# A change to a kernel

A Trainium2 kernel in raw Bass. Each change is traced through the code before it is run; then its result is given, and at the end why.

## The inputs

From the reference program:

~~~python
kernel_name = 'mk_metaformer_d1_conv_nhwc512_r4_fe1062'
_drawn_inputs = setup_inputs
def setup_inputs(seed: int=0):
    np.random.seed(seed)
    _w = jnp.asarray
    def _rec_inputs():
        import jax
        import jax.numpy as jnp
        _gk = jax.random.key(seed)
        x = -0.000125 + 0.9999 * jax.random.normal(jax.random.fold_in(_gk, 1), (16, 16, 16, 128), jnp.float32)
        return x
    x = _rec_inputs()
    def _L0_conv_setup():
        import jax, jax.numpy as jnp
        import numpy as np
        B, H, W, C = (16, 16, 16, 128)
        DIM, VDIM = (64, 64)
        key = jax.random.key(seed)
        ks = jax.random.split(key, 5)
        s = 0.02
        return {'x': jax.random.normal(ks[0], (B, H, W, C), jnp.float32), 'Wq': jax.random.normal(ks[1], (C, DIM), jnp.float32) * s, 'bq': jnp.zeros((DIM,), jnp.float32), 'Wk': jax.random.normal(ks[2], (C, VDIM), jnp.float32) * s, 'bk': jnp.zeros((VDIM,), jnp.float32), 'Wv': jax.random.normal(ks[3], (C, VDIM), jnp.float32) * s, 'bv': jnp.zeros((VDIM,), jnp.float32), 'Wr': jax.random.normal(ks[4], (DIM, C), jnp.float32) * s, 'br': jnp.zeros((C,), jnp.float32)}
    _L0_conv_all = _L0_conv_setup()
    _L0_conv_in = {k: v for k, v in _L0_conv_all.items() if k in ('Wq', 'bq', 'Wk', 'bk', 'Wv', 'bv', 'Wr', 'br')}
    del _L0_conv_all
    def _L0_ffn_setup():
        import jax, jax.numpy as jnp
        import numpy as np
        NUM_EXPERTS = 8
        TOP_K = 2
        key = jax.random.key(seed)
        ks = jax.random.split(key, 6)
        B, S, D, F, E = (2, 512, 128, 384, NUM_EXPERTS)
        scale = 0.02
        return {'x': jax.random.normal(ks[0], (B, S, D), dtype=jnp.float32), 'Wg': jax.random.normal(ks[1], (D, E), dtype=jnp.float32) * scale, 'W1': jax.random.normal(ks[2], (E, D, F), dtype=jnp.float32) * scale, 'W2': jax.random.normal(ks[3], (E, F, D), dtype=jnp.float32) * scale, 'W3': jax.random.normal(ks[4], (E, D, F), dtype=jnp.float32) * scale, 'b3': jax.random.normal(ks[5], (E, F), dtype=jnp.float32) * scale}
    _L0_ffn_all = _L0_ffn_setup()
    _L0_ffn_in = {k: v for k, v in _L0_ffn_all.items() if k in ('Wg', 'W1', 'W2', 'W3', 'b3')}
    del _L0_ffn_all
    return {'x': x, 'L0_conv_Wq': _L0_conv_in['Wq'], 'L0_conv_bq': _L0_conv_in['bq'], 'L0_conv_Wk': _L0_conv_in['Wk'], 'L0_conv_bk': _L0_conv_in['bk'], 'L0_conv_Wv': _L0_conv_in['Wv'], 'L0_conv_bv': _L0_conv_in['bv'], 'L0_conv_Wr': _L0_conv_in['Wr'], 'L0_conv_br': _L0_conv_in['br'], 'L0_ffn_Wg': _L0_ffn_in['Wg'], 'L0_ffn_W1': _L0_ffn_in['W1'], 'L0_ffn_W2': _L0_ffn_in['W2'], 'L0_ffn_W3': _L0_ffn_in['W3'], 'L0_ffn_b3': _L0_ffn_in['b3']}
def setup_inputs(seed=0):
    import zlib
    import numpy as np
    out = dict(_drawn_inputs(seed))
    spreads = {'L0_conv_bq': (0.0, 0.8),
     'L0_conv_bk': (0.0, 0.8),
     'L0_conv_bv': (0.0, 0.8),
     'L0_conv_br': (0.0, 0.1)}
    factors = {'L0_conv_Wq': 8.0,
     'L0_conv_Wk': 8.0,
     'L0_conv_Wv': 8.0,
     'L0_conv_Wr': 8.0,
     'L0_ffn_Wg': 8.0,
     'L0_ffn_W1': 7.884,
     'L0_ffn_W2': 7.832,
     'L0_ffn_W3': 7.863,
     'L0_ffn_b3': 8.0}
    for name, (base, spread) in spreads.items():
        noise = np.random.default_rng([zlib.crc32(name.encode()), seed]).standard_normal(out[name].shape)
        drawn = base * np.exp(spread * noise) if base else spread * noise
        out[name] = jnp.asarray(drawn.astype(out[name].dtype))
    for name, factor in factors.items():
        out[name] = (out[name] * factor).astype(out[name].dtype)
    return out
~~~

## The kernel

This version passes the check below. Parts that the changes do not touch are left out, as marked.

~~~python
from contextlib import ExitStack
import concourse.bass as bass
from concourse import mybir
F32 = mybir.dt.float32
F32R = mybir.dt.float32r
BF16 = mybir.dt.bfloat16
I32 = mybir.dt.int32
U32 = mybir.dt.uint32
ALU = mybir.AluOpType
ACT = mybir.ActivationFunctionType
AX = mybir.AxisListType
P = 128
LN_C_EPS = 1e-6
LN_T_EPS = 1e-5
def ds(start, size):
    return slice(start, start + size) if isinstance(start, int) else bass.ds(start, size)
class Step:
    def __init__(self, pair, offset):
        self.pair, self.offset = pair, offset
        self.par = offset % 2
        self.half = pair + offset // 2
        self.n = pair * 2 + offset
    def shift(self, k):
        return Step(self.pair, self.offset + k)
class Slot:
    def __init__(self, n, ring, tiles):
        self.n, self.size, self.tiles = n, ring, tiles
        self.par = n % 2
        self.ring = n % ring
        self.round = n // ring
    def shift(self, k):
        return Slot(self.n + k, self.size, self.tiles)
    def has(self, k):
        return 0 <= self.n + k < self.tiles
def build(nc, x, Wq, bq, Wk, bk, Wv, bv, Wr, br, Wg, W1, W2, W3, b3, out):
    B, H, W, C = x.shape
    TOK = B * H * W
    NT = TOK // P
    DIM = Wq.shape[1]
    VDIM = Wk.shape[1]
    E, _, F = W1.shape
    TPU = 4
    NU = NT // TPU
    IMG = H * W
    K = 2
# ... lines 46 to 48 left out
    NS = (K * TOK + E * (P - 1)) // P
    SPARE = NS - K * TOK // P
    LOADED_FIRST = 3
# ... lines 52 to 56 left out
    FIRST_STEP = 4
    FINAL = 38
    PHASES = ((2, 0, 16), (4, 16, 32), (6, 32, 48), (7, 48, NS))
    PADS_BEHIND = 47
    MOST = max(end - first for _, first, end in PHASES)
    ROW = P + 2
    RING = 16
# ... lines 64 to 67 left out
    for unit, _, end in PHASES[:-1]:
# ... lines 69 to 73 left out
    with ExitStack() as ctx:
        def sb(name, shape, dt=F32):
            return ctx.enter_context(nc.sbuf_tensor(name, shape, dt))
        def sem(name):
            return ctx.enter_context(nc.semaphore(name))
        bank = [ctx.enter_context(nc.psum_tensor(f"bank{i}", [P, 512], F32)) for i in range(8)]
        ident = sb("ident", [P, P])
        earlier = sb("earlier", [P, P], BF16)
        all_ones = sb("all_ones", [P, P], BF16)
        iota_e = sb("iota_e", [P, E])
        iota_ei = sb("iota_ei", [P, E], I32)
        region_i = sb("region_i", [P, E], I32)
        region = sb("region", [P, E])
        dest_ids = sb("dest_ids", [P, NT, K], I32)
        slot_ids = sb("slot_ids", [1, NS])
# ... lines 89 to 97 stand in the diff
        bkv = sb("bkv", [P, 1])
        wq = sb("wq", [P, DIM])
        bq_col = sb("bq_col", [DIM, 1])
        wr = sb("wr", [DIM, CE])
# ... lines 102 to 107 left out
        ones_row = sb("ones_row", [P, P], F32R)
        wq_t = sb("wq_t", [DIM, C])
        wqr = sb("wqr", [P, CE])
        bq_wide = sb("bq_wide", [DIM, P])
# ... lines 112 to 115 left out
        w_up = sb("w_up", [P, E, 2, 2, F], F32R)
        x_all = sb("x_all", [P, NT, C])
        x1_all = x_all
# ... lines 119 to 125 left out
        shift = sb("shift", [P, 2, TPU])
# ... lines 127 to 137 left out
        row_buf = [sb(f"row_buf{i}", [P, TPU, K, ROW]) for i in range(2)]
# ... lines 139 to 172 left out
        ring_up = sb("ring_up", [1, RING])
        ring_upi = sb("ring_upi", [1, RING], I32)
# ... lines 175 to 178 left out
        mean_of, wr_t, br_wide, br_col = xs[0][:, 0:P], xs[1][:, 0:DIM], xs[2][:, 0:P], xs[3][:, 0:1]
        xs_hi = [sb(f"xs_hi{i}", [P, P], F32R) for i in range(2)]
        xs_lo = [sb(f"xs_lo{i}", [P, P], F32R) for i in range(2)]
        act_rows = [sb(f"act_rows{i}", [P, F]) for i in range(2)]
        act_t = [sb(f"act_t{i}", [P, F]) for i in range(2)]
        UC = TPU * C
        both = sb("both", [P, NU * K * UC])
        w_raw = both[:, 0:E * 2 * F].rearrange("p (e j f) -> p e j f", e=E, j=2)
        ys = [sb(f"ys{i}", [P, P]) for i in range(RESULTS)]
        assert E * 2 * F <= NU * K * UC
        second = [both[:, (u * K + 1) * UC:(u * K + 1) * UC + F] for u in range(4)]
        silu_h = second[0:2]
        pool_consts = sem("pool_consts")
        dve_consts = sem("dve_consts")
        kv_in = sem("kv_in")
        small_in = sem("small_in")
# ... lines 195 to 203 stand in the diff
        wq_t_ps = sem("wq_t_ps")
        wq_t_sb = sem("wq_t_sb")
        wqr_ps = sem("wqr_ps")
# ... lines 207 to 211 left out
        proj_in = sem("proj_in")
# ... lines 213 to 223 left out
        pk_ps = sem("pk_ps")
        pk_sb = sem("pk_sb")
# ... lines 226 to 252 left out
        bq_wide_ready = sem("bq_wide_ready")
# ... lines 254 to 258 left out
        pool_steps = sem("pool_steps")
# ... lines 260 to 273 left out
        h_ps = sem("h_ps")
        g_ps = sem("g_ps")
# ... lines 276 to 282 left out
        y_in = [[sem(f"y_in{i}_{k}") for k in range(K)] for i in range(LAST_RING)]
# ... lines 284 to 286 left out
        POOL_CONSTS = 8
        RANK = 2 * CE
        COUNTS = 2 * CE
        EXPERT_LOADS = 16 * 2
        SCATTERS = K * TPU
        block = ctx.enter_context(nc.Block())
        def at_least(eng, semaphore, value):
            if not (isinstance(value, int) and value <= 0):
                eng.wait_ge(semaphore, value)
# ... lines 296 to 299 left out
        def exists(u):
            return 0 <= u.n < NU
        def has_norms(m):
            return 0 <= m.n < NU + 3
# ... lines 304 to 313 left out
        def slot_of_turn(i, k):
            n = TURNS.get(i.n, {}).get(k)
            return None if n is None else Slot(n, RING, NS)
# ... lines 317 to 320 left out
        def h_of(s):
            return bank[0 if spare(s) else 5][:, 0:F]
        def g_of(s):
            return bank[1 if spare(s) else 6][:, 0:F]
        def act_t_of(s):
            return bank[2 if spare(s) else 7][:, 0:F]
# ... lines 327 to 333 stand in the diff
        def pad_region(eng, e):
            n_rows = eng.value_load(count_i[0:1, e:e + 1], min_val=0, max_val=TOK)
            eng.dma_start(sorted_rows[ds(n_rows + e * REGION, P), :], pad_rows[:, e, :]).then_inc(pads_in, 16)
        @block.sync
        def _(sp):
            def load_x(u):
                at_least(sp, x_in[u.par], u.half * 16)
                sp.dma_start(x_all[:, ds(u.n * TPU, TPU), :].rearrange("p (b s) c -> p b (s c)", s=2),
                             x_tok[:, ds(u.n * 2, 2), :]).then_inc(x_in[u.par], 16)
            load_x(Step(0, 0))
            for dst, src in ((wkv[:, 0:VDIM], Wk), (wkv[:, VDIM:P], Wv),
                             (bkv[0:VDIM, :], bk.unsqueeze(1)), (bkv[VDIM:P, :], bv.unsqueeze(1))):
                sp.dma_start(dst, src).then_inc(kv_in, 16)
            for u in range(1, 4):
                load_x(Step(0, u))
            def load_experts_of(first, last, done):
                sp.dma_start(w_raw[:, first:last, 0, :], W1[first:last].rearrange("e c f -> c e f")).then_inc(done, 16)
                sp.dma_start(w_raw[:, first:last, 1, :], W3[first:last].rearrange("e c f -> c e f")).then_inc(done, 16)
            sp.dma_start(b3_in8[:], b3).then_inc(b3_in, 16)
            load_experts_of(0, LOADED_FIRST, early_in)
            for u in range(4, NU):
                load_x(Step(0, u))
            load_experts_of(LOADED_FIRST, E, late_in)
            for k in range(KF):
                sp.dma_start(w_down[:, :, k * C:(k + 1) * C],
                             W2[:, k * P:(k + 1) * P, :].rearrange("e p d -> p e d")).then_inc(down_in, 16)
            sp.wait_ge(pool_consts, POOL_CONSTS)
# ... lines 361 to 371 stand in the diff
                        if p == len(PHASES) - 1:
                            sp.wait_ge(pads_in, 16 * (E + SPARE))
                        sp.wait_ge(table_ready, p + 1)
                        wait_scattered(sp, Step(0, unit - 1))
                        wait_scattered(sp, Step(0, unit))
                at_least(sp, y_out[s.ring], s.round * 16)
                row = sp.value_load(slot_row[0:1, s.n:s.n + 1], min_val=0, max_val=E * REGION + (SPARE - 1) * P)
                sp.dma_start(xs[s.ring][:], sorted_rows[ds(row, P), :]).then_inc(xs_in[s.ring], 16)
            for n in range(NS):
                load_rows(Slot(n, RING, NS))
                if n == PADS_BEHIND:
                    sp.wait_ge(count_ready, 1)
                    for e in range(E):
                        pad_region(sp, e)
# ... lines 386 to 393 left out
            sp.wait_ge(half_table, 1)
            for b in range(RING):
                count = sp.value_load(first_half[0:1, b:b + 1], min_val=16, max_val=16 * ((NS + RING - 1) // RING))
                wait_in_front(sp, waited_sp, (y_out[b], count))
            load_half(0)
            for b in range(RING):
                sp.wait_ge(y_out[b], 16 * ((NS - b + RING - 1) // RING))
            load_half(1)
        @block.tensor
        def _(pe):
            def transpose_wq():
                pe.wait_ge(proj_in, 16 * 3)
                nc.tensor.transpose(bank[7][0:DIM, 0:P], wq[:], ident[:]).then_inc(wq_t_ps, 1)
            def weights_product():
                pe.wait_ge(wq_t_sb, 1)
                pe.wait_ge(wr_logits_sb, 2)
                nc.tensor.matmul(bank[3][:, 0:CE], wq_t[:], wr[:], start=True, stop=True).then_inc(wqr_ps, 1)
                pe.wait_ge(bq_wide_ready, 1)
                nc.tensor.matmul(bank[3][:, CE:2 * CE], bq_wide[:], wr[:], start=True, stop=True).then_inc(wqr_ps, 1)
            def transpose_wr():
# ... lines 414 to 419 stand in the diff
                pe.wait_ge(wr_t_sb, 1)
                nc.tensor.matmul(bank[3][0:DIM, 2 * CE:2 * CE + E], wr_t, wg_mid[:],
                                 start=True, stop=True).then_inc(wr_logits_ps, 1)
                pe.wait_ge(br_wide_ready, 1)
                nc.tensor.matmul(bank[3][:, 2 * CE + E:2 * CE + 2 * E], br_wide, wg_mid[:],
                                 start=True, stop=True).then_inc(wr_logits_ps, 1)
            def transpose_xn(u):
                pe.wait_ge(xn_ready, u.n + 1)
                at_least(pe, exp_done, u.n)
                for t in range(TPU):
                    last = nc.tensor.transpose(bank[0][:, t * P:(t + 1) * P], xn[u.par][:, t, :], ident[:])
# ... lines 431 to 481 left out
            def count_rows(p):
                pe.wait_ge(rows_ready, PHASES[p][0] + 1)
                pe.wait_ge(mix_sb, min(PHASES[p][0] + 2, NU))
                nc.tensor.matmul(bank[1][:, COUNTS:COUNTS + E], all_ones[:], seen[:],
                                 start=True, stop=True).then_inc(counts_ps, 1)
            def rank(u):
# ... lines 488 to 492 left out
                nc.tensor.matmul(o.rearrange("p (t e) -> p t e", e=E), all_ones[:],
                                 seen[:].unsqueeze(1).broadcast_to([P, TPU, E]), start=False, stop=False)
                for t in range(TPU - 1):
                    rest = TPU - 1 - t
                    last = nc.tensor.matmul(o[:, (t + 1) * E:TPU * E].rearrange("p (t e) -> p t e", e=E), all_ones[:],
# ... lines 498 to 503 stand in the diff
                                     all_ones[:].unsqueeze(1).broadcast_to([P, 4, P]), start=True, stop=True)
            def transpose_rows(s):
                if s.n == FINAL + 1:
                    pe.wait_ge(place_steps, 3 * NU)
                pe.wait_ge(xs_in[s.ring], 16 * s.round + 16)
                nc.tensor.transpose(rows_t_of(s), xs[s.ring][:, 0:P], ident[:]).then_inc(xst_ps, 1)
            def up(s, j, e):
                w = [w_up[:, ds(e, 1), j, half, :].rearrange("p a f -> p (a f)") for half in range(2)]
# ... lines 512 to 522 stand in the diff
                if s.n > FINAL:
                    pe.wait_ge(act_ready, s.n + 1)
                elif s.n == 0:
# ... lines 526 to 528 left out
                for k in range(KF):
                    last = nc.tensor.transpose(act_t_of(s)[:, k * P:(k + 1) * P],
                                               act_rows[s.par][:, k * P:(k + 1) * P], ident[:])
                last.then_inc(actt_ps, 1)
            def down(s, e):
                if s.n >= FINAL - 1:
                    pe.wait_ge(act_t_ready, s.n + 1)
                at_least(pe, y_sb, s.n)
# ... lines 537 to 542 left out
            def load_experts(p):
                _, first, end = PHASES[p]
                pe.wait_ge(table_ready, p + 1)
                _, values = nc.values_load_multi_w_load_instructions(
                    slot_expert[0:1, first:end], engines=(mybir.EngineType.PE,), min_val=0, max_val=E - 1,
# ... lines 548 to 553 left out
            def turn(s):
                if s is None:
                    return
# ... lines 557 to 563 stand in the diff
                    down(s.shift(-3), experts[s.n - 3])
                if s.has(0):
                    pe.wait_ge(xs_lo_ready, s.n + 1)
                if s.has(1):
                    transpose_rows(s.shift(1))
                if s.has(0):
# ... lines 570 to 572 left out
                    up(s, 0, experts[s.n])
                    if 0 < s.n <= FINAL:
                        pe.wait_ge(act_ready, s.n)
# ... lines 576 to 581 stand in the diff
                if exists(old):
                    rank(old)
                if exists(new):
                    logits_of_x(new)
                for p, (unit, _, _) in enumerate(PHASES[:-1]):
                    if i.n - 2 == unit:
                        load_experts(p)
                turn(slot_of_turn(i, 1))
                if exists(i):
                    weigh_tokens(i)
                if i.n == -2:
# ... lines 593 to 606 stand in the diff
                    attend(i)
# ... lines 608 to 622 stand in the diff
            for n in range(FINAL, NS + 3):
                if n == PHASES[-1][1]:
                    load_experts(len(PHASES) - 1)
                turn(Slot(n, RING, NS))
        @block.scalar
        def _(act):
            for dst, src in ((wq[:], Wq), (wr[:, 0:C], Wr), (bq_col[:], bq.unsqueeze(1))):
                act.dma_start(dst, src).then_inc(proj_in, 16)
            for dst, src in ((wg[:], Wg), (br_col, br.unsqueeze(1)), (br_row[:, 0:C], br.partition_broadcast(2))):
                act.dma_start(dst, src).then_inc(small_in, 16)
            nc.scalar.preload_act_table_set("natural_log_exp_and_others")
            def copy_wq():
                act.wait_ge(wq_t_ps, 1)
                nc.scalar.activation(wq_t[:], bank[7][0:DIM, 0:P], ACT.Copy).then_inc(wq_t_sb, 1)
            def copy_products():
                act.wait_ge(wqr_ps, 2)
                nc.scalar.activation(wqr[:], bank[3][:, 0:CE], ACT.Copy).then_inc(wqr_sb, 1)
                nc.scalar.activation(bqr[:], bank[3][:, CE:2 * CE], ACT.Copy).then_inc(wqr_sb, 1)
            def copy_wr_t():
                act.wait_ge(wr_t_ps, 1)
                nc.scalar.activation(wr_t, bank[3][0:C, 0:DIM], ACT.Copy).then_inc(wr_t_sb, 1)
            def copy_logits_of_weights():
                act.wait_ge(wr_logits_ps, 2)
                nc.scalar.activation(wr[:, C:CE], bank[3][0:DIM, 2 * CE:2 * CE + E], ACT.Copy).then_inc(wr_logits_sb, 1)
                nc.scalar.activation(br_row[:, C:CE], bank[3][0:2, 2 * CE + E:2 * CE + 2 * E],
                                     ACT.Copy).then_inc(wr_logits_sb, 1)
            def round_br():
                act.wait_ge(small_in, 16 * 3)
                act.wait_ge(wr_logits_sb, 2)
                act.wait_ge(dve_consts, 3)
                nc.scalar.activation(ones_row[:], two_ones[:], ACT.Copy)
                nc.scalar.activation(br_hi[:], br_row[:], ACT.Copy).then_inc(br_hi_ready, 1)
            def normalise_x(u):
                act.wait_ge(shift_ready, u.n + 1)
                at_least(act, xk_ps, u.n - 1)
                for t in range(TPU):
                    last = nc.scalar.activation(xn[u.par][:, t, :],
                                                x_all[:, ds(u.n * TPU + t, 1), :].rearrange("p a c -> p (a c)"),
                                                ACT.Identity, bias=shift[:, 0, t:t + 1], scale=rstd[:, 0, t:t + 1])
                last.then_inc(xn_ready, 1)
            def copy_xnt(u):
                act.wait_ge(xnt_ps, u.n + 1)
                at_least(act, x_logits_ps, u.n)
                nc.scalar.activation(xn_t[:], bank[0][:], ACT.Copy).then_inc(xnt_sb, 1)
# ... lines 667 to 673 left out
            def normalise_probs(u):
                act.wait_ge(inv_ready, u.n + 1)
                at_least(act, attn_ps, u.n - 1)
                for m in range(2):
                    last = nc.scalar.activation(probs[u.par][:, m, :], exps[:, m, :], ACT.Copy,
                                                scale=inv_sum[:, m:m + 1])
                last.then_inc(probs_ready, 1)
            def copy_pk(u):
                act.wait_ge(pk_ps, u.n + 1)
                at_least(act, xk_ps, u.n)
                nc.scalar.activation(pk[:], bank[1][:, 0:TPU * VDIM].rearrange("p (t v) -> p t v", t=TPU),
                                     ACT.Copy).then_inc(pk_sb, 1)
            def copy_xk(u):
                act.wait_ge(xk_ps, u.n + 1)
                at_least(act, mix_ps, u.n)
                nc.scalar.activation(xk[:], bank[1][:, 3 * P:4 * P], ACT.Copy).then_inc(xk_sb, 1)
            def normalise_t(u):
                act.wait_ge(shift_ready, u.n + 4)
# ... lines 692 to 707 stand in the diff
                nc.scalar.activation(log_var[:], var_eps[:], ACT.Ln).then_inc(log_steps, 1)
                act.wait_ge(log_steps, m.n + 1)
                nc.scalar.activation(rough[:], log_var[:], ACT.Exp, scale=-0.5).then_inc(rough_ready, 1)
# ... lines 711 to 713 left out
            def copy_rows_t(s):
                act.wait_ge(xst_ps, s.n + 1)
                at_least(act, g_ps, s.n - 1)
                nc.scalar.activation(xs_hi[s.par][:], rows_t_of(s), ACT.Copy).then_inc(xs_hi_ready, 1)
            def silu(s):
                act.wait_ge(h_ps, s.n + 1)
                at_least(act, act_ready, s.n - 1)
                nc.scalar.activation(silu_h[s.par][:], h_of(s), ACT.Silu).then_inc(silu_ready, 1)
            def scale_result(s):
                act.wait_ge(y_ps, s.n + 1)
                if s.has(-RESULTS):
                    last = s.shift(-RESULTS)
                    act.wait_ge(y_out[last.ring], last.round * 16 + 16)
                nc.scalar.activation(ys[s.n % RESULTS][:], bank[4][:, 0:C], ACT.Copy,
                                     scale=xs[s.ring][:, WEIGHT:WEIGHT + 1]).then_inc(y_sb, 1)
            def turn(s):
                if s is None:
                    return
                if s.has(-3):
                    scale_result(s.shift(-3))
                if s.has(1) and s.n >= FINAL:
                    copy_rows_t(s.shift(1))
                if s.has(0):
                    silu(s)
                if s.has(1) and s.n < FINAL:
# ... lines 739 to 745 stand in the diff
                if i.n > FIRST_STEP:
# ... lines 747 to 788 stand in the diff
            def store(u):
                act.wait_ge(res_ready, u.n + 1)
                act.dma_start(out_tok[:, ds(u.n * 2, 2), :],
                              both[:, ds((u.n * K + 1) * UC, UC)].rearrange("p (b m) -> p b m", b=2)
                              ).then_inc(out_done, 16)
            with act.Fori(0, NU // 2) as q:
                store(Step(q, 0))
                store(Step(q, 1))
# ... lines 797 to 802 stand in the diff
            nc.vector.memset(seen[:], 0.0)
# ... lines 804 to 820 stand in the diff
            def stats_of_x(u):
                wait_in_front(dve, waited_dve, (x_in[u.par], u.half * 16 + 16))
                for t in range(TPU):
                    last = nc.vector.bn_stats(stats[:, 0, t, :],
                                              x_all[:, ds(u.n * TPU + t, 1), :].rearrange("p a c -> p (a c)"))
                last.then_inc(bn_c_steps, 1)
                wait_in_front(dve, waited_dve, (bn_c_steps, u.n * 2 + 1), *mean_var_read(u.n))
                for t in range(TPU):
                    last = nc.vector.bn_aggr(mean_var[:, 0, t, :], stats[:, 0, t, :])
                last.then_inc(bn_c_steps, 1)
# ... lines 831 to 840 left out
            def add_eps(m):
                at_least(dve, rough_ready, m.n)
                if exists(m):
                    dve.wait_ge(bn_c_steps, m.n * 2 + 2)
                at_least(dve, bn_t_steps, (m.n - 2) * 2)
                nc.vector.tensor_tensor(var_eps[:], mean_var[:, :, :, 1], eps[:], ALU.add).then_inc(var_ready, 1)
# ... lines 847 to 858 left out
            def split_br():
                dve.wait_ge(br_hi_ready, 1)
                nc.vector.tensor_tensor(br_lo[:], br_row[:], br_hi[:].bitcast(F32), ALU.subtract)
                after(nc.vector.tensor_scalar(br_first[:], br_hi[:].bitcast(F32), ident[0:2, 0:1], None, ALU.mult),
                      br_steps, 1)
                nc.vector.scalar_tensor_tensor(out=br_parts[0:2, :], in0=br_lo[:].bitcast(F32), scalar=ident[0:2, 1:2],
                                               in1=br_first[:], op0=ALU.mult, op1=ALU.add).then_inc(br_ready, 1)
# ... lines 866 to 872 left out
            def max_kv(u):
# ... lines 874 to 876 left out
                nc.vector.tensor_scalar(exp_bias[:], neg_max[:], bkv[:, 0:1], bkv[:, 0:1],
                                        ALU.subtract, ALU.add).then_inc(kv_bias, 1)
# ... lines 879 to 912 left out
            def centre_wg():
                dve.wait_ge(small_in, 16 * 3)
                nc.vector.tensor_copy(br_wide, br_col.broadcast_to([C, P])).then_inc(br_wide_ready, 1)
                dve.wait_ge(wg_mean_ps, 1)
                nc.vector.tensor_tensor(wg_mid[:], wg[:], bank[6][:, 0:E], ALU.subtract).then_inc(wg_mid_ready, 1)
            def choose_experts(u):
# ... lines 919 to 922 left out
                after(nc.vector.tensor_tensor(
                    chosen[:], iota_e[:].unsqueeze(1).unsqueeze(1).broadcast_to([P, K, TPU, E]),
                    top_idx[:, :, 0:K].rearrange("p t k -> p k t").unsqueeze(3).broadcast_to([P, K, TPU, E]),
                    ALU.is_equal), pick_steps, u.n * 3 + 3)
# ... lines 927 to 938 stand in the diff
                dve.wait_ge(gap_exp_ready, u.n + 1)
                after(nc.vector.tensor_scalar(gap_den[:], gap_exp[:], 1.0, None, ALU.add), weight_steps, u.n * 2 + 1)
                after(nc.vector.reciprocal(row_buf[u.par][:, :, 0, WEIGHT], gap_den[:]), weight_steps, u.n * 2 + 2)
                nc.vector.tensor_tensor(row_buf[u.par][:, :, 1, WEIGHT], gap_exp[:], row_buf[u.par][:, :, 0, WEIGHT],
                                        ALU.mult)
                for k, way in ((0, TOK), (1, -TOK)):
                    nc.vector.scalar_tensor_tensor(
                        out=rows_i[:, :, k, DEST], in0=swapped[:], scalar=float(way),
                        in1=dest_ids[:, ds(u.n * TPU, TPU), k], op0=ALU.mult, op1=ALU.add)
                dve.wait_ge(rank_ps, u.n + 1)
                after(nc.vector.tensor_tensor(place[:], bank[3][:, RANK:RANK + TPU * E].rearrange("p (t e) -> p t e", e=E),
                                              region[:].unsqueeze(1).broadcast_to([P, TPU, E]), ALU.add),
                      place_steps, u.n * 3 + 1)
                after(nc.vector.tensor_tensor(place_of[:].rearrange("p (k t) e -> p k t e", k=K), chosen[:],
# ... lines 953 to 986 left out
            def fill_slots(p):
                last = p == len(PHASES) - 1
                _, first, end = PHASES[p]
# ... lines 990 to 1020 left out
            def split_rows(s):
                dve.wait_ge(xs_hi_ready, s.n + 1)
                nc.vector.tensor_tensor(xs_lo[s.par][:], rows_t_of(s), xs_hi[s.par][:].bitcast(F32),
                                        ALU.subtract).then_inc(xs_lo_ready, 1)
            def gated(s):
                dve.wait_ge(silu_ready, s.n + 1)
                dve.wait_ge(g_ps, s.n + 1)
                at_least(dve, actt_ps, s.n - 1)
                nc.vector.tensor_tensor(act_rows[s.par][:], silu_h[s.par][:], g_of(s),
                                        ALU.mult).then_inc(act_ready, 1)
            def copy_act_t(s):
                dve.wait_ge(actt_ps, s.n + 1)
                at_least(dve, y_ps, s.n - 1)
                nc.vector.tensor_copy(act_t[s.par][:], act_t_of(s)).then_inc(act_t_ready, 1)
            def turn(s):
                if s is None:
                    return
                if s.has(-2):
                    copy_act_t(s.shift(-2))
                if s.has(1):
                    split_rows(s.shift(1))
                if s.has(0):
# ... lines 1043 to 1049 stand in the diff
                    find_shift(later)
                if exists(new):
                    max_kv(new)
                if i.n >= 0 and has_norms(later):
# ... lines 1054 to 1082 stand in the diff
                    choose_pair(i)
                    add_x(i)
                for p in phase:
                    share_rows(p)
# ... lines 1087 to 1104 stand in the diff
                if n == FINAL:
                    count_first_half()
            def add_half(u, k, done):
                x1 = x1_all[:, ds(u.n * TPU, TPU), :].rearrange("p t c -> p (t c)")
                y = both[:, ds((u.n * K + k) * UC, UC)]
# ... lines 1110 to 1112 left out
                nc.vector.tensor_tensor(y if k == 1 else x1, x1, y, ALU.add).then_inc(done, 1)
            for k, done in ((0, half_ready), (1, res_ready)):
                for u in range(NU):
                    add_half(Slot(u, LAST_RING, NU), k, done)
        @block.gpsimd
        def _(pool):
            nc.gpsimd.memset(ident[:], 0.0)
            nc.gpsimd.memset(earlier[:], 1.0)
            nc.gpsimd.memset(pad_rows[:], 0.0).then_inc(pool_steps, 1)
            pool.wait_ge(pool_steps, 1)
            nc.gpsimd.affine_select(out=ident[:], in_=ident[:], compare_op=ALU.not_equal, fill=1.0, base=0,
                                    pattern=[[-1, P]], channel_multiplier=1).then_inc(pool_consts, 1)
            nc.gpsimd.affine_select(out=earlier[:], in_=earlier[:], compare_op=ALU.is_gt, fill=0.0, base=0,
                                    pattern=[[1, P]], channel_multiplier=-1).then_inc(pool_consts, 1)
            nc.gpsimd.iota(iota_ei[:], [[1, E]], base=0, channel_multiplier=0).then_inc(pool_consts, 1)
            nc.gpsimd.iota(region_i[:], [[REGION, E]], base=0, channel_multiplier=0).then_inc(pool_consts, 1)
            nc.gpsimd.iota(dest_ids[:].rearrange("p (b s) k -> p b s k", s=2), [[2 * P, NT // 2], [1, 2], [TOK, K]],
                           base=0, channel_multiplier=2).then_inc(pool_consts, 1)
            nc.gpsimd.iota(slot_ids_i[:], [[P, NS]], base=0, channel_multiplier=0).then_inc(pool_consts, 1)
            nc.gpsimd.iota(ring_upi[:], [[-P, RING]], base=(PHASES[-1][1] + RING - 1) * P,
# ... lines 1133 to 1139 stand in the diff
                for c in range(first, end):
                    k, t = c // TPU, c % TPU
                    nc.gpsimd.indirect_dma_start(
                        out=sorted_rows.ap(),
                        out_offset=bass.IndirectOffsetOnAxis(ap=position[u.par][:, c:c + 1], axis=0),
                        in_=row_buf[u.par][:, t, k, :], in_offset=None).then_inc(scattered[u.par], 16)
# ... lines 1146 to 1156 left out
            def iteration(i):
                old = i.shift(-1)
# ... lines 1159 to 1181 left out
~~~

## The check

Each version is built for the chip and then run in the instruction-level simulator with its race detector on. The run must end, and the outputs must be finite and agree with the reference within bounds. A version can fail by a data race, a semaphore race, a deadlock, NaN or inf, wrong values, a read of memory that it has not written, or a refusal by the build. The simulator fills memory that was never written with NaN and refuses most reads of bytes that still belong to an earlier tile. The race detector takes semaphore waits and drains, with what follows from them, as order. Queue order serves between TensorE's matmuls and transposes, except in the row-tile case below; on another engine it does not order a compute instruction's write after an earlier compute instruction's read, whatever the distance. It also counts as data races, when nothing orders them, two engines on one PSUM bank and 32-partition quadrant, reads included; two matmuls from different row tiles of one tiling mode into one bank and quadrant; and two Pool instructions in which different Q7 cores both read or both write the same 16 partitions, the cores being counted from each operand's start partition. A wait on an engine's compute instruction covers its earlier compute instructions. Most reads of SBUF or PSUM bytes last written under another tensor's name are refused, padding included.

## Change 1, to the kernel above

~~~diff
--- before.py
+++ after.py
@@ -89,9 +89,8 @@
         slot_ids_i = sb("slot_ids_i", [1, NS], I32)
         up_to = sb("up_to", [1, E, E])
         b3_in8 = sb("b3_in8", [E, F])
-        b3_hi = sb("b3_hi", [E, F], F32R)
-        b3_lo = sb("b3_lo", [E, F], F32R)
-        b3_parts = sb("b3_parts", [P, E, F], F32R)
+        elim = sb("elim", [P, P])
+        b3_row = sb("b3_row", [E, E, P])
         eps = sb("eps", [P, 2, TPU])
         pad_rows = sb("pad_rows", [P, E + SPARE, ROW])
         wkv = sb("wkv", [P, P])
@@ -195,9 +194,8 @@
         b3_in = sem("b3_in")
         early_in = sem("early_in")
         late_in = sem("late_in")
-        b3_hi_ready = sem("b3_hi_ready")
-        b3_lo_ready = sem("b3_lo_ready")
-        b3_ready = sem("b3_ready")
+        elim_ready = sem("elim_ready")
+        up_ps = sem("up_ps")
         up_hi_ready = sem("up_hi_ready")
         up_lo_ready = sem("up_lo_ready")
         down_in = sem("down_in")
@@ -327,7 +325,9 @@
         def rows_t_of(s):
             return bank[3][:, 0:P] if s.n > FINAL else bank[5][:, F:F + P]
         def experts_of_step(i):
-            return {-1: (0,), 0: (1, 2), 1: (3, 4), 2: (5, 6, 7)}.get(i.n, ())
+            return {-1: (None, 0), 0: (1, 2), 1: (3, 4), 2: (5, 6), 3: (7, None)}.get(i.n, (None, None))
+        def up_banks(e):
+            return (bank[4], bank[5]) if e % 2 == 0 else (bank[6], bank[7])
         def wait_scattered(eng, u):
             if u.n >= 0:
                 eng.wait_ge(scattered[u.par], 16 * SCATTERS * (u.half + 1))
@@ -361,11 +361,6 @@
             for i in range(SPARE):
                 first = E * REGION + i * P
                 sp.dma_start(sorted_rows[first:first + P, :], pad_rows[:, E + i, :]).then_inc(pads_in, 16)
-            sp.wait_ge(pool_steps, 2)
-            for part, done, half in ((b3_hi, b3_hi_ready, 0), (b3_lo, b3_lo_ready, 1)):
-                sp.wait_ge(done, 1)
-                for e in range(E):
-                    sp.dma_start(b3_parts[:].bitcast(F32)[half:half + 1, e, :], part[:].bitcast(F32)[e:e + 1, :]).then_inc(b3_ready, 16)
             def load_rows(s):
                 for p, (unit, first, _) in enumerate(PHASES):
                     if s.n == first:
@@ -414,6 +409,7 @@
                 nc.tensor.transpose(bank[3][0:C, 0:DIM], wr[:, 0:C], ident[0:DIM, 0:DIM]).then_inc(wr_t_ps, 1)
             def mean_of_wg():
                 pe.wait_ge(small_in, 16 * 3)
+                pe.wait_ge(dve_consts, 2)
                 nc.tensor.matmul(bank[6][:, 0:E], mean_of, wg[:], start=True, stop=True).then_inc(wg_mean_ps, 1)
             def logits_of_weights():
                 pe.wait_ge(wg_mid_ready, 1)
@@ -498,6 +494,15 @@
                                             member[:, t:t + 1, :].broadcast_to([P, rest, E]),
                                             start=False, stop=(rest == 1))
                 last.then_inc(rank_ps, 1)
+            def remake_up(e):
+                pe.wait_ge(early_in if e < LOADED_FIRST else late_in, EXPERT_LOADS)
+                pe.wait_ge(elim_ready, 1)
+                pe.wait_ge(b3_in, 16)
+                at_least(pe, up_lo_ready, e - 1)
+                h, g = up_banks(e)
+                nc.tensor.matmul(h[:, 0:F], elim[:], w_raw[:, e, 0, :], start=True, stop=True)
+                nc.tensor.matmul(g[:, 0:F], elim[:], w_raw[:, e, 1, :], start=True, stop=False)
+                nc.tensor.matmul(g[:, 0:F], b3_row[:, e, :], b3_in8[:], start=False, stop=True).then_inc(up_ps, 1)
             def keep_busy(n, o=bank[7]):
                 for _ in range(n):
                     nc.tensor.matmul(o[:].rearrange("p (a b) -> p a b", a=4), all_ones[:],
@@ -512,11 +517,7 @@
                 o = (h_of, g_of)[j](s)
                 nc.tensor.matmul(o, xs_hi[s.par][:], w[0], start=True, stop=False)
                 nc.tensor.matmul(o, xs_lo[s.par][:], w[0], start=False, stop=False)
-                last = nc.tensor.matmul(o, xs_hi[s.par][:], w[1], start=False, stop=(j == 0))
-                if j == 1:
-                    last = nc.tensor.matmul(o, ones_row[:], b3_parts[:, ds(e, 1), :].rearrange("p a f -> p (a f)"),
-                                            start=False, stop=True)
-                last.then_inc((h_ps, g_ps)[j], 1)
+                nc.tensor.matmul(o, xs_hi[s.par][:], w[1], start=False, stop=True).then_inc((h_ps, g_ps)[j], 1)
             def transpose_act(s):
                 if s.n == FINAL + 1:
                     pe.wait_ge(x1_ready, NU)
@@ -557,7 +558,6 @@
                 if s.n == -1:
                     pe.wait_ge(up_lo_ready, E)
                     pe.wait_ge(down_in, 16 * KF)
-                    pe.wait_ge(b3_ready, 16 * 2 * E)
                 if s.has(-2):
                     transpose_act(s.shift(-2))
                 if s.has(-3):
@@ -576,6 +576,8 @@
                     up(s, 1, experts[s.n])
             def iteration(i):
                 later, new, old = i.shift(2), i.shift(1), i.shift(-1)
+                warm_up = 0 <= i.n < FIRST_STEP
+                middle, end = experts_of_step(i)
                 turn(slot_of_turn(i, 0))
                 if exists(i):
                     transpose_probs(i)
@@ -593,14 +595,15 @@
                     transpose_wq()
                     transpose_wr()
                     mean_of_wg()
+                if warm_up:
+                    at_least(pe, up_lo_ready, 2 * i.n)
+                    keep_busy(4)
                 turn(slot_of_turn(i, 2))
                 if exists(i):
                     mix_channels(i)
+                if warm_up:
+                    keep_busy(3)
                 turn(slot_of_turn(i, 3))
-                if i.n == -2:
-                    logits_of_weights()
-                if i.n == -1:
-                    weights_product()
                 turn(slot_of_turn(i, 4))
                 if exists(i):
                     spread_br(i)
@@ -608,15 +611,23 @@
                 for p, (unit, _, _) in enumerate(PHASES):
                     if old.n == unit:
                         count_rows(p)
+                if middle is not None:
+                    remake_up(middle)
                 turn(slot_of_turn(i, 5))
                 if exists(later):
                     transpose_xn(later)
+                if i.n == -1:
+                    weights_product()
                 turn(slot_of_turn(i, 6))
                 turn(slot_of_turn(i, 7))
                 if exists(later):
                     project_kv(later)
-            pe.wait_ge(dve_consts, 2)
-            keep_busy(10)
+                if i.n == -2:
+                    logits_of_weights()
+                if end is not None:
+                    remake_up(end)
+            pe.wait_ge(dve_consts, 1)
+            keep_busy(14)
             pe.wait_ge(pool_consts, POOL_CONSTS)
             pe.wait_ge(kv_in, 16 * 4)
             run_units(iteration)
@@ -692,16 +703,15 @@
                 wait_scattered(act, u.shift(-2))
                 for t in range(TPU):
                     last = nc.scalar.activation(
-                        row_buf[u.par][:, t, :, 0:C],
-                        x1_all[:, ds(u.n * TPU + t, 1), :].broadcast_to([P, K, C]),
+                        row_buf[u.par][:, t, :, 0:C - 1],
+                        x1_all[:, ds(u.n * TPU + t, 1), 0:C - 1].broadcast_to([P, K, C - 1]),
                         ACT.Identity, bias=shift[:, 1, t:t + 1], scale=rstd[:, 1, t:t + 1])
                 last.then_inc(tn_ready, 1)
             def round_weights(e):
-                act.wait_ge(early_in if e < LOADED_FIRST else late_in, EXPERT_LOADS)
-                nc.scalar.activation(w_up[:, e, :, 0, :], w_raw[:, e], ACT.Copy).then_inc(up_hi_ready, 1)
-            def round_b3():
-                act.wait_ge(b3_in, 16)
-                nc.scalar.activation(b3_hi[:], b3_in8[:], ACT.Copy).then_inc(b3_hi_ready, 1)
+                act.wait_ge(up_ps, e + 1)
+                for j in range(2):
+                    last = nc.scalar.activation(w_up[:, e, j, 0, :], up_banks(e)[j][:, 0:F], ACT.Copy)
+                last.then_inc(up_hi_ready, 1)
             def rough_rstd(m):
                 act.wait_ge(var_ready, m.n + 1)
                 at_least(act, shift_ready, m.n)
@@ -739,7 +749,8 @@
                     copy_rows_t(s.shift(1))
             def iteration(i):
                 later, new, old = i.shift(2), i.shift(1), i.shift(-1)
-                weights = experts_of_step(i)
+                middle, _ = experts_of_step(i)
+                _, before = experts_of_step(old)
                 turn(slot_of_turn(i, 0))
                 if exists(i):
                     copy_pk(i)
@@ -747,42 +758,44 @@
                     nc.scalar.preload_act_table_set("natural_log_exp_and_others")
                 if has_norms(later):
                     rough_rstd(later)
+                if i.n < 0 and exists(later):
+                    normalise_x(later)
+                if i.n == -2:
+                    copy_wq()
+                    copy_wr_t()
                 if exists(new):
                     exp_kv(new)
+                if i.n == -1:
+                    copy_xnt(later)
+                    normalise_probs(new)
+                    copy_logits_of_weights()
+                    copy_products()
+                    round_br()
                 if exists(old):
                     exp_gap(old)
                 if i.n >= FIRST_STEP:
                     nc.scalar.preload_act_table_set("silu_and_others")
                 turn(slot_of_turn(i, 1))
-                if i.n == -1:
-                    copy_logits_of_weights()
-                    round_br()
                 if exists(i):
                     copy_xk(i)
                 turn(slot_of_turn(i, 2))
                 if exists(old):
                     normalise_t(old)
-                for e in weights[:1]:
-                    round_weights(e)
+                if before is not None:
+                    round_weights(before)
                 turn(slot_of_turn(i, 3))
-                if exists(later):
+                if i.n >= 0 and exists(later):
                     normalise_x(later)
-                if i.n == -2:
-                    copy_wq()
-                    copy_wr_t()
                 turn(slot_of_turn(i, 4))
-                if exists(new):
+                if i.n >= 0 and exists(new):
                     normalise_probs(new)
-                if i.n == -1:
-                    copy_products()
-                    round_b3()
                 turn(slot_of_turn(i, 5))
                 turn(slot_of_turn(i, 6))
-                if exists(later):
+                if i.n != -1 and exists(later):
                     copy_xnt(later)
                 turn(slot_of_turn(i, 7))
-                for e in weights[1:]:
-                    round_weights(e)
+                if middle is not None:
+                    round_weights(middle)
             run_units(iteration)
             for n in range(FINAL, NS + 3):
                 turn(Slot(n, RING, NS))
@@ -797,6 +810,7 @@
             act.wait_ge(out_done, 16 * NU)
         @block.vector
         def _(dve):
+            nc.vector.memset(all_ones[:], 1.0).then_inc(dve_consts, 1)
             nc.vector.memset(eps[:, 0], LN_C_EPS)
             nc.vector.memset(eps[:, 1], LN_T_EPS)
             nc.vector.memset(mean_var[:], 0.0)
@@ -804,17 +818,23 @@
             nc.vector.memset(two_ones[:], 0.0)
             nc.vector.memset(br_parts[:].bitcast(F32), 0.0)
             nc.vector.memset(done_rows[:], 0.0)
-            nc.vector.memset(mean_of, 1.0 / C)
-            nc.vector.memset(all_ones[:], 1.0).then_inc(dve_consts, 1)
-            dve.wait_ge(pool_consts, POOL_CONSTS)
-            nc.vector.tensor_copy(iota_e[:], iota_ei[:])
-            nc.vector.tensor_copy(region[:], region_i[:])
-            nc.vector.tensor_copy(ring_up[:], ring_upi[:])
-            nc.vector.tensor_copy(slot_ids[:], slot_ids_i[:]).then_inc(dve_consts, 1)
+            nc.vector.memset(mean_of, 1.0 / C).then_inc(dve_consts, 1)
             dve.wait_ge(dve_consts, 2)
             nc.vector.memset(two_ones[0:2, :], 1.0).then_inc(dve_consts, 1)
-            nc.vector.tensor_tensor(up_to[:], iota_e[0:1, :].unsqueeze(1).broadcast_to([1, E, E]),
-                                    iota_e[0:1, :].unsqueeze(2).broadcast_to([1, E, E]), ALU.is_le)
+            def convert_consts():
+                dve.wait_ge(pool_consts, POOL_CONSTS)
+                nc.vector.tensor_copy(iota_e[:], iota_ei[:])
+                nc.vector.tensor_copy(region[:], region_i[:])
+                nc.vector.tensor_copy(ring_up[:], ring_upi[:])
+                nc.vector.tensor_copy(slot_ids[:], slot_ids_i[:])
+                nc.vector.memset(row_buf[0][:, :, :, C - 1], 1.0)
+                nc.vector.memset(row_buf[1][:, :, :, C - 1], 1.0)
+                nc.vector.tensor_scalar(elim[:], ident[:], ident[:, P - 1:P], None, ALU.subtract)
+                nc.vector.memset(b3_row[:], 0.0).then_inc(dve_consts, 1)
+                dve.wait_ge(dve_consts, 4)
+                nc.vector.tensor_copy(b3_row[:, :, P - 1], ident[0:E, 0:E]).then_inc(elim_ready, 1)
+                nc.vector.tensor_tensor(up_to[:], iota_e[0:1, :].unsqueeze(1).broadcast_to([1, E, E]),
+                                        iota_e[0:1, :].unsqueeze(2).broadcast_to([1, E, E]), ALU.is_le)
             def after(ins, semaphore, value):
                 ins.then_inc(semaphore, 1)
                 dve.wait_ge(semaphore, value)
@@ -927,12 +947,10 @@
                 nc.vector.tensor_tensor(member[:], chosen[:, 0], chosen[:, 1], ALU.add).then_inc(member_ready, 1)
             def split_up(e):
                 dve.wait_ge(up_hi_ready, e + 1)
-                nc.vector.tensor_tensor(w_up[:, e, :, 1, :], w_raw[:, e],
-                                        w_up[:].bitcast(F32)[:, e, :, 0, :], ALU.subtract).then_inc(up_lo_ready, 1)
-            def split_b3():
-                dve.wait_ge(b3_hi_ready, 1)
-                nc.vector.tensor_tensor(b3_lo[:], b3_in8[:], b3_hi[:].bitcast(F32),
-                                        ALU.subtract).then_inc(b3_lo_ready, 1)
+                for j in range(2):
+                    last = nc.vector.tensor_tensor(w_up[:, e, j, 1, :], up_banks(e)[j][:, 0:F],
+                                                   w_up[:].bitcast(F32)[:, e, j, 0, :], ALU.subtract)
+                last.then_inc(up_lo_ready, 1)
             def weigh_and_place(u):
                 rows_i = row_buf[u.par][:].bitcast(I32)
                 wait_scattered(dve, u.shift(-2))
@@ -1043,7 +1061,8 @@
                     gated(s)
             def iteration(i):
                 later, new, old = i.shift(2), i.shift(1), i.shift(-1)
-                weights = experts_of_step(i)
+                middle, _ = experts_of_step(i)
+                _, before = experts_of_step(old)
                 phase = [p for p, (unit, _, _) in enumerate(PHASES) if old.n == unit]
                 turn(slot_of_turn(i, 0))
                 if i.n < 0 and has_norms(later):
@@ -1054,29 +1073,26 @@
                     find_shift(later)
                 if exists(old):
                     scale_gap(old)
-                if i.n == -2:
-                    dve.wait_ge(proj_in, 16 * 3)
-                    nc.vector.tensor_copy(bq_wide[:], bq_col[:].broadcast_to([DIM, P])).then_inc(bq_wide_ready, 1)
-                    dve.wait_ge(kv_in, 16 * 4)
-                    centre_wg()
                 turn(slot_of_turn(i, 1))
                 if exists(new):
                     scale_x_logits(new)
+                if i.n == -1:
+                    stats_of_x(i.shift(3))
+                    add_eps(i.shift(3))
                 turn(slot_of_turn(i, 2))
                 if exists(new):
                     invert_sums(new)
+                if i.n == -1:
+                    convert_consts()
+                    split_br()
                 if exists(old):
                     weigh_and_place(old)
                 turn(slot_of_turn(i, 3))
-                if i.n == -1:
-                    split_br()
                 if exists(i):
                     add_mix_bias(i)
                 turn(slot_of_turn(i, 4))
-                if exists(i.shift(3)):
+                if i.n != -1 and exists(i.shift(3)):
                     stats_of_x(i.shift(3))
-                for e in weights[:1]:
-                    split_up(e)
                 turn(slot_of_turn(i, 5))
                 if exists(i):
                     add_logits(i)
@@ -1087,18 +1103,21 @@
                 turn(slot_of_turn(i, 6))
                 if exists(i):
                     stats_of_x1(i)
-                if has_norms(i.shift(3)):
+                if i.n != -1 and has_norms(i.shift(3)):
                     add_eps(i.shift(3))
+                if i.n == -2:
+                    dve.wait_ge(proj_in, 16 * 3)
+                    nc.vector.tensor_copy(bq_wide[:], bq_col[:].broadcast_to([DIM, P])).then_inc(bq_wide_ready, 1)
+                    dve.wait_ge(kv_in, 16 * 4)
+                    centre_wg()
                 for p in phase:
                     fill_slots(p)
                 turn(slot_of_turn(i, 7))
                 if exists(i):
                     choose_experts(i)
-                for e in weights:
-                    if e != weights[0]:
+                for e in (before, middle):
+                    if e is not None:
                         split_up(e)
-                if i.n == -1:
-                    split_b3()
             run_units(iteration)
             for n in range(FINAL, NS + 3):
                 turn(Slot(n, RING, NS))
@@ -1133,7 +1152,6 @@
                            channel_multiplier=0).then_inc(pool_consts, 1)
             nc.gpsimd.iota(pad_rows[:].bitcast(I32)[:, :, DEST], [[P, E + SPARE]], base=K * TOK,
                            channel_multiplier=1).then_inc(pool_consts, 1)
-            nc.gpsimd.memset(b3_parts[:].bitcast(F32), 0.0).then_inc(pool_steps, 1)
             def scatter_rows(u, first, end):
                 if first == 0:
                     wait_in_front(pool, waited_pool, (tn_ready, u.n + 1), (rows_ready, u.n + 1))
~~~

### Trace

1. Hunks in order.
 - Buffers: `b3_hi/lo/parts` go; `elim` [P,P] and `b3_row` [E,E,P] come. SBUF falls: 1536+1536+12288 bytes per partition out, 512+4096 in.
 - Semaphores: three b3 ones go; `elim_ready` and `up_ps` come.
 - `experts_of_step` now gives (middle, end); `up_banks` gives banks 4,5 or 6,7.
 - SP loses the `b3_parts` DMAs and its `pool_steps` wait of 2.
 - PE: `mean_of_wg` waits `dve_consts` 2. `remake_up` and warm-up `keep_busy` are new. The bias matmul leaves `up`, and `logits_of_weights` and `weights_product` move.
 - ACT: `normalise_t` writes C-1 columns, `round_weights` reads PSUM, and the warm-up order changes.
 - DVE: constants go to `convert_consts`, `split_up` reads PSUM, and some calls move.
 - Pool: one memset goes.

2. Is the new arithmetic right? `elim` is `ident` minus its column 127 per partition. Hence elim[p,m] is delta(p,m) for p<127, -1 at p=127 with m<127, and 0 in column 127. The product gives W[m]-W[127] for m<127 and 0 in row 127. `b3_row[:, e, P-1]` becomes ident[0:8,0:8], so the second matmul puts b3[e] in row 127 of g only. A layer-normed row sums to zero up to rounding, so x127 = -sum of the others, and the freed column holds 1.0. The sum equals x@W plus b3 for g and x@W for h. Pad rows are zeros and carry no bias, and their weight is also zero. The values hold.

3. Who fills column 127 of `row_buf`? `memset(row_buf[0][:, :, :, C - 1], 1.0)` on DVE, and the same for buffer 1. ACT writes 0:127, while WEIGHT and DEST are separate DVE columns. Pool's scatter waits `(rows_ready, u.n + 1)`; rows are made ready after `weigh_and_place` on DVE, later than the memset at step -1. That wait covers earlier DVE instructions, and nothing overwrites the column. Closed.

4. The `dve_consts` increments: `all_ones` 1, `mean_of` 2, `two_ones[0:2]` 3, `b3_row` 4. PE waits 1 before `keep_busy(14)`, which reads only `all_ones`; `mean_of_wg` waits 2 for `mean_of`; ACT `round_br` waits 3. In `convert_consts` the wait for 4 stands before the copy into `b3_row` and before `up_to` reads `iota_e`. `elim_ready` sits on the copy after it, so `elim` is covered. `ident` comes from Pool under `pool_consts` 8: two selects and six iotas are 8 without the removed memset, which incremented `pool_steps`.

5. Does ACT's step -2 still find its producers? DVE's `find_shift(0)` is in the early `i.n < 0` branch, so `normalise_x(0)` gets `shift_ready` 1. `copy_wq` and `copy_wr_t` wait for PE transposes that precede `mean_of_wg`. PE then does `transpose_xn(0)`, `project_kv(0)` and `logits_of_weights`; the last needs `wg_mid_ready` from DVE's late `centre_wg`, whose own need is `wg_mean_ps`, already issued. `add_eps(1)` needs `rough_ready` 1 from ACT's first action. No cycle.

6. Step -1 on ACT: `rough_rstd(1)`, `normalise_x(1)`, `exp_kv(0)`, `copy_xnt(1)`, `normalise_probs(0)`, the logits copy, products, `round_br`.
 - `copy_xnt(1)` needs `xnt_ps` 2 and `x_logits_ps` 1. PE issues `logits_of_x(0)` and then `transpose_xn(1)`, whose `exp_done` 1 comes from the earlier `exp_kv(0)`.
 - `normalise_probs(0)` needs `invert_sums(0)`; before it DVE now runs `stats_of_x(2)` and `add_eps(2)`, needing `rough_ready` 2, which ACT has already given.
 - `copy_products` needs `weights_product`, which PE reaches after `transpose_xn(1)` and which waits `wr_logits_sb` 2, incremented just before.
 - `split_br` follows `convert_consts` and waits `br_hi_ready`; ACT gets there because `inv_ready` came first.
 The cycle suspected in the moved calls does not form. The body of `mean_var_read` is left out.

7. Bank 3 at step -1: ACT reads the weight logits after waiting on `xnt_ps` 2, hence after all earlier PE writes. PE's next write there, `weights_product`, waits `wr_logits_sb` 2. Later `mix_channels(0)` depends on `copy_xk(0)`, behind `copy_products` on ACT. The bodies of `project_kv` and `logits_of_x` are left out.

8. Expert order. PE end of step -1: expert 0; step 0: 1,2; step 1: 3,4; step 2: 5,6; step 3: 7. ACT at step i rounds `before` then `middle`: 0,1; 2,3; 4,5; 6,7. DVE splits in the same order at each step's end. So `up_ps`, `up_hi_ready` and `up_lo_ready` all count 0 to 7 in order.

9. Are banks reused too early? `remake_up(e)` waits `up_lo_ready` e-1, so expert e-2, the previous owner of that pair, has been split; its ACT read precedes through `up_hi_ready`. While DVE reads pair e, ACT may read e+1 in the other pair. `remake_up(2)` at the end of step 0 waits 1, from `split_up(0)`. DVE reaches that once ACT has rounded 0, whose matmuls are long issued, so no hang. For expert 7 the wait is 6, given at the end of step 2.

10. `keep_busy` writes bank 7. At step 1 it waits 2, so expert 1 is split; at step 2 it waits 4, covering 3; at step 3 it waits 6, covering 5. At step 0 bank 7's last reader is `copy_wq`, and `weights_product` waited `wq_t_sb`. The three extra matmuls fall before `remake_up(middle)` on PE. Bank 6's old reader is `wg_mid`, waited by `logits_of_weights`.

11. Is `remake_up` legal? fp32 operands from SBUF, 384 columns in one bank. The group opens with start=True and ends with the K=8 matmul. Both begin at row 0; a K=8 tile and a full-array tile are not two row tiles of one tiling mode. The Trainium skill states that matmuls start and complete in program order. The K=8 matmul spans all 128 output columns. `split_up` has one PSUM input and one SBUF input, as VectorE permits.

12. `w_raw` shares `both` with `silu_h`. PE is now its last reader. `silu` waits `h_ps`, a later PE instruction, so the overwrite is ordered; turn -1 still waits `up_lo_ready` 8. That turn must come after `remake_up(7)` at step 3; TURNS is left out, but `load_experts(0)` runs at step 4 and FIRST_STEP is 4.

13. Removed waits: `b3_ready` guarded only a deleted buffer, and SP's `pool_steps` wait was needed only by deleted DMAs. `pad_rows` stays behind `pool_consts`. PE takes over `early_in`, `late_in` and `b3_in`.

14. No fault was found. The riskiest new access is the alternating PSUM pairs shared with `keep_busy`, closed by `at_least(pe, up_lo_ready, e - 1)` and `at_least(pe, up_lo_ready, 2 * i.n)`. What remains open is the mixed K=8 and K=128 group and the unseen banks. The forecast is a pass.

Verdict before the run: it passes the check (chance of passing: 77 in 100).

### Result

The version passed the check. It also gave the right result on a Trainium2 chip.

## Why change 1 passed

A near version failed with a data race:

~~~text
PsumBankConflict: PSUM bank conflict (core 0): Activation READ(bank1) and the earlier PE WRITE(bank1) both use PSUM bank 1, partitions 0-31, and nothing orders them: the earlier instruction is PE instruction #49 and engine Activation is only synchronized with PE instructions through #42.
Prior Instruction I-1564 :  PE Matmult out=[dt.float32@bank1_set:[[512, 128], [1, 512]]] in=[dt.bfloat16@all_ones_set:[[128, 128], [0, 4], [1, 128]], dt.bfloat16@all_ones_set:[[128, 128], [1, 128]]] start_tensor_calc=True stop_tensor_calc=True tile_size=(128, 128) tile_position=(0, 0) 
[cut]
~~~

From that version to this one:

~~~diff
--- before.py
+++ after.py
@@ -504,5 +504,5 @@
                 nc.tensor.matmul(g[:, 0:F], elim[:], w_raw[:, e, 1, :], start=True, stop=False)
                 nc.tensor.matmul(g[:, 0:F], b3_row[:, e, :], b3_in8[:], start=False, stop=True).then_inc(up_ps, 1)
-            def keep_busy(n, o=bank[1]):
+            def keep_busy(n, o=bank[7]):
                 for _ in range(n):
                     nc.tensor.matmul(o[:].rearrange("p (a b) -> p a b", a=4), all_ones[:],
@@ -589,6 +589,4 @@
                     if i.n - 2 == unit:
                         load_experts(p)
-                if warm_up:
-                    keep_busy(3)
                 turn(slot_of_turn(i, 1))
                 if exists(i):
@@ -599,10 +597,11 @@
                     mean_of_wg()
                 if warm_up:
-                    keep_busy(2)
+                    at_least(pe, up_lo_ready, 2 * i.n)
+                    keep_busy(4)
                 turn(slot_of_turn(i, 2))
                 if exists(i):
                     mix_channels(i)
                 if warm_up:
-                    keep_busy(2)
+                    keep_busy(3)
                 turn(slot_of_turn(i, 3))
                 turn(slot_of_turn(i, 4))
@@ -620,6 +619,4 @@
                 if i.n == -1:
                     weights_product()
-                if warm_up:
-                    keep_busy(2)
                 turn(slot_of_turn(i, 6))
                 turn(slot_of_turn(i, 7))
~~~

The easiest place to break was the new warm-up filler. `keep_busy` writes all 512 columns of a bank and carries no semaphore.

In the near version `o=bank[1]` put it where `copy_pk` reads columns from 0 and `copy_xk` reads `3 * P:4 * P`. The message names the `all_ones` matmul into bank 1 and a later Activation read synchronized with PE only through #42, while the write is #49. Which copy read is not named; `copy_pk` or `copy_xk` is likely. The rule, in the message, the stated check and the Trainium skill's PSUM page alike: two engines on one bank and quadrant need an order, reads included.

This version moves the filler to `bank[7]` and puts `at_least(pe, up_lo_ready, 2 * i.n)` before the first burst. Printed warm-up readers of bank 7 are `round_weights` and `split_up` for odd experts. At steps 1, 2 and 3 the waits of 2, 4 and 6 cover experts 1, 3 and 5. At step 0, `weights_product` has already waited `wq_t_sb` behind `copy_wq`. The second burst precedes `remake_up(middle)`, so TensorE's program order covers the next writer. The bursts before `turn(slot_of_turn(i, 1))` and after `weights_product` are gone. Bank 7 without the wait is not run.

The trace in hindsight. Step 10 decided it: it followed `keep_busy` on bank 7 through steps 0 to 3 with waits of 2, 4 and 6, and step 14 named that access as the riskiest; the near version failed through the same filler, though on bank 1. Recounted: eight Pool increments in step 4, expert order 0 to 7 in step 8, and the wait of 6 for expert 7 in step 9 all agree with the code. Steps 6, 7 and 12 rest partly on left-out lines (`mean_var_read`, `project_kv`, `logits_of_x`, TURNS), as does the `rows_ready` placement in step 3. The pass and the separate chip run settle the K=8 and K=128 group and the unseen bank users for this program.

To carry over. When filler matmuls without a semaphore are added, list every other engine that reads or writes the bank and quadrants they write, and check that the filler is ordered after the last such access before it, and that every later such access is ordered after the filler.
